# Two-layer graph network with attention, graph convolutions and expert feed-forward

A Trainium2 kernel in raw Bass, and a series of changes to it. Each change is traced through the code, then its result is given.

The kernel keeps 1250 nodes as ten tiles of 125 and multiplies fp16 high and low halves of activations and weights into four `ps` banks. For each stage in `NORM0` the vector engine takes row statistics, gpsimd turns them into a scale and bias, the scalar engine normalises into `z`, and the tensor engine transposes `z` into `pt`. The scalar and vector engines then write the high and low halves of the transposed tile. Gpsimd also splits each weight slot into `wh` and `wl`. All engines run their own streams, ordered against each other by counting semaphores such as `st_ready`, `turn_lo`, `w_split`, `slot_begun`, `mm_done` and `evac`.

## The inputs

The reference program's inputs, by name, type and shape:

~~~text
x: float32 [1250, 1024]
src: int32 [20000]
dst: int32 [20000]
edge_type_2: int32 [20000]
L0_gnn_W: float32 [1024, 1024]
L0_gnn_b: float32 [1024]
L0_mix_W_qkv: float32 [1024, 3072]
L0_mix_gamma: float32 [1024]
L0_mix_beta: float32 [1024]
L0_mix_W_out: float32 [1024, 1024]
L0_mix_b_out: float32 [1024]
L0_ffn_w_gate: int32 [384, 1024]
L0_ffn_w_up: int32 [384, 1024]
L0_ffn_w_down: int32 [1024, 384]
L1_gnn_ln_weight: float32 [1024]
L1_gnn_W_rel: float32 [2, 1024, 286]
L1_gnn_W_root: float32 [1024, 286]
L1_gnn_conv_bias: float32 [286]
L1_gnn_wo_weight: float32 [286, 1024]
L1_mix_w_qkv: float32 [3072, 1024]
L1_mix_w_out: float32 [1024, 1024]
L1_mix_b_out: float32 [1024]
L1_ffn_Wg: float32 [1024, 8]
L1_ffn_W1: float32 [8, 1024, 256]
L1_ffn_b1: float32 [8, 256]
L1_ffn_W2: float32 [8, 256, 1024]
L1_ffn_b2: float32 [8, 1024]
~~~

## The kernel

This version passes the check below. Parts that the changes do not touch are left out, as marked.

~~~python
from contextlib import ExitStack
import numpy as np
import concourse.bass as bass
from concourse import mybir
F32 = mybir.dt.float32
F16 = mybir.dt.float16
I16 = mybir.dt.int16
I32 = mybir.dt.int32
U32 = mybir.dt.uint32
ALU = mybir.AluOpType
ACT = mybir.ActivationFunctionType
AX = mybir.AxisListType
NODES, DIM, EDGES = 1250, 1024, 20000
TN, NT = 125, 10
KD = DIM // 128
HEADS, DH = 16, 64
PAIRS = HEADS // 2
CH = ((0, 500), (500, 500), (1000, 250))
HID = 384
FF, FFP = 286, 288
FB = FFP // 3
NREL = 2
NE, HE = 8, 256
EP, ET = 125, EDGES // 125
ST = 512
NB = NT * NREL
NST = 60
assert NST * ST >= EDGES + NB * (ST - 1) - ST + 1 and NST % 2 == 0
XS, WS, QS, VS, OS0 = 2.0**10, 2.0**8, 2.0**3, 2.0**6, 2.0**6
PS = QS * QS * DH**0.5
OS1, GS, AS, HS, YS = 2.0**4, 2.0**6, 2.0**6, 2.0**4, 2.0**4
SLOTS = [("mix0_qkv", PAIRS), ("mix0_out", 4), ("gnn0", 4), ("ffn_up", 3), ("ffn_down", 1),
         ("gnn1", 3), ("gnn1_out", 1), ("mix1_qkv", PAIRS), ("mix1_out", 4), ("moe", 2 * NE)]
ATT = 16 + 6 * NT
TILES = [("mix0", PAIRS * ATT), ("mix0_out", 4 * NT), ("gnn0", 4 * NT), ("agg0", 2 * NT), ("ffn_up", 18),
         ("ffn_down", 2 * NT), ("gnn1", 5 * NT), ("gnn1_out", 2 * NT), ("mix1", PAIRS * 18),
         ("mix1_out", 4 * NT), ("gate", 30), ("moe", 26 * NE - 6)]
TURNS = [("ln0", NT), ("lnO", NT), ("agg0", 2 * NT), ("ln1", NT), ("ln2", NT), ("gnn1", NT), ("tO", NT), ("ln3", NT)]
def firsts(table):
    at, out = 0, {}
    for name, n in table:
        out[name] = at
        at += n
    return out
# ... lines 45 to 48 left out
    def __init__(self, eng, sem):
        self.eng, self.sem, self.base, self.local, self.reg, self.per = eng, sem, 0, 0, None, 0
    def value(self):
        v = self.base + self.local
        return v if self.reg is None else self.reg * self.per + v
    def link(self, ins):
        ins.then_inc(self.sem, 1)
        self.local += 1
        self.eng.wait_ge(self.sem, self.value())
    def add(self, ins):
        ins.then_inc(self.sem, 1)
        self.local += 1
    def enter(self, reg, per):
        self.base, self.local, self.reg, self.per = self.base + self.local, 0, reg, per
    def leave(self, n):
        assert self.local == self.per, (self.local, self.per)
        self.base, self.local, self.reg = self.base + n * self.per, 0, None
def build_program(nc, A, out):
    with ExitStack() as ctx:
        def region(name, size):
            t = ctx.enter_context(nc.sbuf_tensor(name, [128, size // 2], F16))
# ... lines 70 to 81 left out
        def sb(name, shape, dt):
            return ctx.enter_context(nc.sbuf_tensor(name, shape, dt))
        def sem(name):
            return ctx.enter_context(nc.semaphore(name))
# ... lines 86 to 89 left out
        WR = region("WR", 12288 + 4 * 6144)
        SR = region("SR", S1 + 29000)
        XTh, XTl = R0(0, F16, KD, NODES), R0(20000, F16, KD, NODES)
        OT0h, OT0l = R2(0, F16, KD, NODES), R2(20000, F16, KD, NODES)
        X = R1(0, F32, NT, DIM, parts=TN)
# ... lines 95 to 180 left out
        ps = ctx.enter_context(nc.psum_tensor("ps", [128, 4, 512], F32))
        pt = ctx.enter_context(nc.psum_tensor("pt", [128, 2, 2, 512], F32))
        pb = [ps[:, 0:3, :].rearrange("p a b -> p (a b)"),
              pt[:, :, :, :].rearrange("p a b c -> p (a b c)")]
        edges_d = nc.dram_tensor("edges_sorted", (NST * ST, 2), F32, kind="Internal").ap()
        bc_d = nc.dram_tensor("counts", (TN, NB, NODES), I16, kind="Internal").ap()
# ... lines 187 to 244 left out
        def load(eng, n, dst, src):
            if not isinstance(n, int) or n > 0:
                eng.wait_ge(w_split, n)
            eng.dma_start(dst, src).then_inc(w_loaded, 16)
        def one(ap):
            return ap.rearrange("a p n -> p (a n)")
        def turn_view(s, blocks=KD, parts=128, width=TN):
            if blocks <= 4:
                return pt[0:parts, s, 0, 0:blocks * width].rearrange("p (k n) -> p k n", n=width)
            return pt[0:parts, s, :, 0:4 * width].rearrange("p b (k n) -> p b k n", n=width)
        def nodes_of(t, i):
            return t[:, :, bass.ds(i * TN, TN)].rearrange("p (b k) n -> p b k n", b=2)
        def row(t, i):
            return t[:, bass.ds(i, 1)].rearrange("p a n -> p (a n)")
        def piped(make, copy, eng, chain=None, per=0):
            make(0, 0)
            with eng.Fori(0, NT // 2 - 1) as j:
                if chain:
                    chain.enter(j, per)
                for s in range(2):
                    make(j * 2 + (s + 1), 1 - s)
                    copy(j * 2 + s, s)
            if chain:
                chain.leave(NT // 2 - 1)
            make(NT - 1, 1)
            copy(NT - 2, 0)
            copy(NT - 1, 1)
        NORM0 = {"ln0": 0, "lnO": NT, "ln1": 2 * NT, "ln2": 3 * NT, "ln3": 4 * NT}
        def norm_stats(ch, i, s, tile):
            nc.vector.bn_stats(stats[:, s, 0], tile[:, 0:512])
            ch.link(nc.vector.bn_stats(stats[:, s, 1], tile[:, 512:1024]))
            ch.add(nc.vector.tensor_copy(tick[:, 1:2], tick[:, 0:1]))
            nc.vector.bn_aggr(mv[:, s], stats[:, s].rearrange("p a b -> p (a b)")).then_inc(mv_ready, 1)
        def norm_scale(pool, ch, stage, i, s):
            pool.wait_ge(mv_ready, i + (NORM0[stage] + 1))
            ch.add(nc.gpsimd.tensor_tensor(negm[:, s], mv[:, s, 0:1], units[0:TN, 0:1], ALU.mult))
            ch.link(nc.gpsimd.tensor_tensor(veps[:, s], mv[:, s, 1:2], units[0:TN, 1:2], ALU.add))
            ch.link(nc.gpsimd.tensor_tensor(rstd[:, s], veps[:, s], halves[:, 0:1], ALU.pow))
            nc.gpsimd.tensor_tensor(nbias[:, s], negm[:, s], rstd[:, s], ALU.mult).then_inc(st_ready, 1)
        def turn_lows(dve, stage, i, s, hi, lo, scale):
            dve.wait_ge(turn_hi, i + (H0[stage] + 1))
            nc.vector.scalar_tensor_tensor(nodes_of(lo, i), turn_view(s), scale, nodes_of(hi, i),
                                           ALU.mult, ALU.subtract).then_inc(turn_lo, 1)
        def norm_dve(dve, ch, stage, hi, lo, scale, src=X):
            piped(lambda i, s: norm_stats(ch, i, s, row(src, i)),
                  lambda i, s: turn_lows(dve, stage, i, s, hi, lo, scale), dve, ch, 4)
        def norm_act(act, stage, hi, scale, src=X, signal=None):
            r0 = TURN0[stage]
            def make(i, s):
                if stage in NORM0:
                    act.wait_ge(st_ready, i + (NORM0[stage] + 1))
                act.wait_ge(turn_done, i + (r0 - 1))
                if stage == "ln2" and not (isinstance(i, int) and i < 2):
                    act.wait_ge(zx_added, i - 1)
                q = nc.scalar.activation(z[s][:, 0:DIM], row(src, i), ACT.Identity, bias=nbias[:, s],
                                         scale=rstd[:, s]) if stage in NORM0 else \
                    nc.scalar.activation(z[s][:, 0:DIM], row(src, i), ACT.Copy)
                q.then_inc(signal or z_ready, 1)
                if stage == "ln2":
                    act.wait_ge(z_ready, i + (Z0[stage] + 1))
                    nc.scalar.activation(bcast[0], z[s][:, 0:DIM], ACT.Square,
                                         accum_out=ssq[:, bass.ds(i, 1)]).then_inc(sq_done, 1)
            def copy(i, s):
                act.wait_ge(turn_done, i + (r0 + 1))
                nc.scalar.activation(nodes_of(hi, i), turn_view(s), ACT.Copy, scale=scale).then_inc(turn_hi, 1)
            piped(make, copy, act)
        def turn_pe(pe, stage):
            r0 = TURN0[stage]
            with pe.Fori(0, NT // 2) as j:
                for s in range(2):
                    pe.wait_ge(z_ready, j * 2 + (Z0[stage] + s + 1))
                    pe.wait_ge(turn_lo, j * 2 + (r0 + s - 1))
                    turn8(s)
        def turn_ahead(pe, stage, product):
            r0 = TURN0[stage]
            with pe.Fori(0, 3) as j:
                for s in range(2):
                    pe.wait_ge(z_ready, j * 2 + (Z0[stage] + s + 1))
                    pe.wait_ge(turn_lo, j * 2 + (r0 + s - 1))
                    turn8(s)
            for i in range(6, NT):
                pe.wait_ge(z_ready, Z0[stage] + i + 1)
                pe.wait_ge(turn_lo, r0 + i - 1)
                turn8(i % 2)
                product([i - 6])
            pe.wait_ge(turn_lo, r0 + NT)
            product(range(4, NT))
        def turn8(s):
            for k in range(KD):
                t = nc.tensor.transpose(pt[:, s, k // 4, k % 4 * TN:(k % 4 + 1) * TN],
                                        z[s][:, k * 128:(k + 1) * 128], ident[0:TN, 0:TN])
            t.then_inc(turn_done, 1)
        def wait_ring(pe, T):
            if not isinstance(T, int) or T >= 4:
                pe.wait_ge(evac, T - 3)
        def three(o, terms):
            n, first = len(terms), None
            for k, (ah, al, bh, bl) in enumerate(terms):
                m = nc.tensor.matmul(o, ah, bh, start=(k == 0), stop=False)
                first = first or m
                nc.tensor.matmul(o, ah, bl, start=False, stop=False)
                m = nc.tensor.matmul(o, al, bh, start=False, stop=(k == n - 1))
            return first, m
        def gemm_nodes(pe, n, T, b, s, xh, xl, nk, width, chunks, kparts=None, tiles=range(NT)):
            pe.wait_ge(w_split, n + 1)
            kp = kparts or [128] * nk
            Wh, Wl = (w[s][:, 0:nk * width * chunks].rearrange("p (k n) -> p k n", k=nk) for w in (wh, wl))
            for i in tiles:
                for c in range(chunks):
                    t = i * chunks + c
                    wait_ring(pe, T + t)
                    cols, at = slice(c * width, (c + 1) * width), slice(i * TN, (i + 1) * TN)
                    x, m = three(ps[0:TN, (b + t) % 4, 0:width],
                                 [(xh[0:kp[k], k, at], xl[0:kp[k], k, at], Wh[0:kp[k], k, cols], Wl[0:kp[k], k, cols])
                                  for k in range(nk)])
                    if t == 0:
                        x.then_inc(slot_begun, 1)
                    m.then_inc(mm_done, 1)
        def gemm_features(pe, T, b, Wh, Wl, begin=False):
            for c, (off, w) in enumerate(CH):
                wait_ring(pe, T + c)
                x, m = three(ps[:, (b + c) % 4, 0:w],
                             [(Wh(k), Wl(k), XTh[:, k, off:off + w], XTl[:, k, off:off + w]) for k in range(KD)])
                if begin and c == 0:
                    x.then_inc(slot_begun, 1)
                m.then_inc(mm_done, 1)
        def out_loop(eng, stage, tile_stage, body):
            n0, T0 = SLOT0[stage], TILE0[tile_stage]
            with eng.Fori(0, 2) as j:
                for s in range(2):
                    body(j * 2 + (n0 + s), j * (2 * NT) + (T0 + s * NT), (T0 + s * NT) % 4, s, j * 2 + s)
        def add_to_x(dve, T, b, i, cols, scale):
            dve.wait_ge(mm_done, T + 1)
            x = X[:, i, cols]
            nc.vector.scalar_tensor_tensor(x, ps[0:TN, b % 4, 0:x.shape[1]], scale, x,
                                           ALU.mult, ALU.add).then_inc(evac, 1)
        def whole_nodes(T, b, width, chunks, body):
            for i in range(NT):
                for c in range(chunks):
                    body(T + (i * chunks + c), b + i * chunks + c, i, c)
        def qkv0_pe(pe, n, T, s):
            pe.wait_ge(w_split, n + 1)
            W = [w[s].rearrange("p (k j n) -> p k j n", k=KD, j=3) for w in (wh, wl)]
            t = 0
            for j in range(2):
                for off, w in CH:
# ... lines 391 to 393 left out
                    if t == 0:
                        a.then_inc(slot_begun, 1)
                    b.then_inc(mm_done, 1)
                    t += 1
# ... lines 398 to 404 left out
        def qkv0_act(act, p, T, s):
            for j in range(2):
                for c, (off, w) in enumerate(CH):
# ... lines 408 to 411 left out
                    nc.scalar.activation(scr[2 * j][:, off:off + w], ps[:, t % 4, 0:w], ACT.Copy,
                                         scale=QS / (XS * WS)).then_inc(hi_done, 1)
            for i in range(NT):
                t = 6 + i
# ... lines 416 to 418 left out
                nc.scalar.activation(Vst[s][:, i, :, 0:DH],
                                     ps[0:TN, t % 4, 0:128].rearrange("p (h d) -> p h d", h=2), ACT.Copy,
                                     scale=VS / (XS * WS)).then_inc(hi_done, 1)
        def qkv0_dve(dve, p, T, s):
            for j in range(2):
# ... lines 424 to 430 left out
            for i in range(NT):
                t = 6 + i
                dve.wait_ge(hi_done, T + (t + 1))
                nc.vector.scalar_tensor_tensor(
                    Vst[s][:, i, :, DH:128], ps[0:TN, t % 4, 0:128].rearrange("p (h d) -> p h d", h=2),
                    VS / (XS * WS), Vst[s][:, i, :, 0:DH], ALU.mult, ALU.subtract).then_inc(evac, 1)
        SHUF = 12 * 16
        def shuffle(eng, p, T, s):
# ... lines 439 to 448 left out
        GROUPS = [(h, c) for h in range(2) for c in range(3)]
        SKEW = 2
# ... lines 451 to 481 left out
        def fold_pe(pe, p, h):
            pe.wait_ge(acc_out, p * 6 + (3 * h + 3))
            if not (isinstance(p, int) and p == 0 and h == 0):
                pe.wait_ge(fold_out, p * 2 + h)
            for i in range(NT):
                m = nc.tensor.matmul(pt[0:TN, 1, i // 5, i % 5 * DH:(i % 5 + 1) * DH],
                                     ot[h][:, i * TN:(i + 1) * TN], fold[:, :], start=True, stop=True)
            m.then_inc(fold_done, 1)
# ... lines 490 to 513 left out
        def fold_act(act, p, h):
            act.wait_ge(fold_done, p * 2 + (h + 1))
            nc.scalar.activation(
                O0[:, :, bass.ds(p * 128 + h * DH, DH)].rearrange("p (a b) d -> p a b d", a=2),
                pt[0:TN, 1, :, 0:5 * DH].rearrange("p a (b d) -> p a b d", d=DH), ACT.Copy).then_inc(fold_out, 1)
        def attn_dve(dve, p, T, s):
            for u in range(6 * NT):
                w = CH[GROUPS[u // NT][1]][1]
                dve.wait_ge(hi_done, T + (u + 1))
                nc.vector.scalar_tensor_tensor(Pl[u % 4][:, 0:w], ps[0:TN, u % 4, 0:w], 0.0, Ph[u % 4][:, 0:w],
                                               ALU.max, ALU.subtract).then_inc(evac, 1)
        def mix0(eng, qkv, attn):
            T0 = TILE0["mix0"]
            qkv(eng, 0, T0, 0)
            def step(p, s, tail=False):
                if not tail:
                    qkv(eng, p + 1, p * ATT + (T0 + 16), 1 - s)
                    attn(eng, p, p * ATT + (T0 + 32), s)
                else:
                    attn(eng, p, p * ATT + (T0 + 16), s)
            step(0, 0)
            step(1, 1)
            with eng.Fori(1, 3) as j:
                for s in range(2):
                    step(j * 2 + s, s)
            step(6, 0)
            step(7, 1, tail=True)
        def pairs1(eng, first, second, chain=None, per=0):
            T0 = TILE0["mix1"]
            first(0, T0, T0, 0)
            with eng.Fori(0, PAIRS // 2 - 1) as j:
                if chain:
                    chain.enter(j, per)
                for s in range(2):
                    p = j * 2 + s
                    first(j * 2 + (s + 1), j * 36 + (T0 + 13 + 18 * s), T0 + 13 + 18 * s, 1 - s)
                    second(p, j * 36 + (T0 + 26 + 18 * s), T0 + 26 + 18 * s, s)
            if chain:
                chain.leave(PAIRS // 2 - 1)
            p = PAIRS - 2
            first(p + 1, T0 + 13 + 18 * p, T0 + 13 + 18 * p, 1)
            second(p, T0 + 26 + 18 * p, T0 + 26 + 18 * p, 0)
            second(p + 1, T0 + 13 + 18 * (p + 1), T0 + 13 + 18 * (p + 1), 1)
# ... lines 557 to 567 left out
        def up_slot(e):
            return SLOT0["moe"] if isinstance(e, int) and e == 0 else e * 2 + (SLOT0["moe"] - 1)
        def moe_up_pe(pe, e, T, s, b=None):
            b = T if b is None else b
            pe.wait_ge(w_split, up_slot(e) + 1)
            par = 0 if isinstance(e, int) and e == 0 else 1
            W = [w[par][:, 0:2048].rearrange("p (k n) -> p k n", k=KD) for w in (wh, wl)]
            for h in range(2):
                cols = slice(h * 128, (h + 1) * 128)
                gemm_features(pe, T + 3 * h, b + 3 * h, lambda k: W[0][:, k, cols], lambda k: W[1][:, k, cols],
                              begin=(h == 0))
        def moe_down_pe(pe, e, T, s, b):
            pe.wait_ge(m_done, e * 6 + 6)
            lastone = isinstance(e, int) and e == NE - 1
            n = e * 2 + (SLOT0["moe"] + 2) if not lastone else SLOT0["moe"] + 2 * NE - 1
            gemm_nodes(pe, n, T, b, 1 if lastone else 0, MHh[s], MHl[s], 2, 512, 2)
        def soft_tiles(soft, p, T, b, s):
            for t in range(13):
# ... lines 586 to 590 left out
                E = p * 13 + t
                soft(T + t, b + t, E, (s + t) % 2, view)
        @block.tensor
        def _(pe):
            pe.wait_ge(const_ready, 1)
            for i in range(NT):
                pe.wait_ge(z_ready, i + 1)
                if i >= 2:
                    pe.wait_ge(turn_lo, i - 1)
                turn8(i % 2)
            pe.wait_ge(e_total, 1)
            pe.wait_ge(turn_lo, NT)
            nc.tensor.matmul(pt[0:EP, 0, 0, 0:NB], lower[0:EP, 0:EP], small[:, 0, :], start=True, stop=True)
            nc.tensor.matmul(pt[0:EP, 0, 1, 0:NB], ones[0:EP, 0:EP], small[:, 0, :], start=True,
                             stop=True).then_inc(e_sums, 1)
            mix0(pe, qkv0_pe, attn_pe)
            pe.wait_ge(fold_out, HEADS)
            T0 = TILE0["mix0_out"]
            turn_ahead(pe, "lnO", lambda tiles: gemm_nodes(pe, 8, T0, T0, 0, OT0h, OT0l, KD, 256, 1, tiles=tiles))
            for i in range(1, 4):
                gemm_nodes(pe, 8 + i, T0 + NT * i, T0 + NT * i, i % 2, OT0h, OT0l, KD, 256, 1)
            out_loop(pe, "gnn0", "gnn0", lambda n, T, b, s, i: gemm_nodes(
                pe, n, T, b, s, XTh, XTl, KD, 256, 1))
            pe.wait_ge(evac, TILE0["agg0"])
            with pe.Fori(0, NST // 2) as j:
                for s in range(2):
                    st = j * 2 + s
                    for q in range(4):
                        pe.wait_ge(oh_ready, st * 4 + (q + 1))
                        if q == 0:
                            pe.wait_ge(rows_out, st + 1)
                        for c, (off, w) in enumerate(((0, 512), (512, 512), (1024, 226))):
                            m = nc.tensor.matmul(pb[s][0:TN, off:off + w], ohs[q][:, 0:TN],
# ... lines 624 to 627 left out
            def turn(i, s):
                pe.wait_ge(z_ready, i + (Z0["agg0"] + 1))
                for a in range(2):
                    pe.wait_ge(turn_lo, i * 2 + (r0 + a - 1))
                    for k in range(KD if a == 0 else 2):
                        kk = k + a * KD
                        t = nc.tensor.transpose(pt[0:TN, a, k // 4, k % 4 * TN:(k % 4 + 1) * TN],
                                                z[s][:, kk * TN:(kk + 1) * TN], ident[0:TN, 0:TN])
                    t.then_inc(turn_done, 1)
            def gather(i, s):
                pe.wait_ge(at_lo, i + 1)
                for c in range(2):
                    wait_ring(pe, i * 2 + (T0 + c))
                    _, m = three(ps[0:TN, (T0 + 2 * s + c) % 4, :],
                                 [(ATh[s][:, k], ATl[s][:, k], G0h[:, k, c * 512:(c + 1) * 512],
                                   G0l[:, k, c * 512:(c + 1) * 512]) for k in range(NT)])
                    m.then_inc(mm_done, 1)
            piped(turn, gather, pe)
            turn_pe(pe, "ln1")
            pe.wait_ge(turn_lo, TURN0["ln1"] + NT)
            for i in range(3):
                n, T = SLOT0["ffn_up"] + i, TILE0["ffn_up"] + 6 * i
                pe.wait_ge(w_split, n + 1)
                V = [w[n % 2][:, 0:2048].rearrange("p (k j n) -> p k j n", k=KD, j=2) for w in (wh, wl)]
                for c, (off, w) in enumerate(CH):
                    for j in range(2):
                        t = T + 2 * c + j
                        wait_ring(pe, t)
                        x, m = three(ps[:, t % 4, 0:w], [(V[0][:, k, j], V[1][:, k, j], XTh[:, k, off:off + w],
                                                          XTl[:, k, off:off + w]) for k in range(KD)])
                        if c + j == 0:
                            x.then_inc(slot_begun, 1)
                        m.then_inc(mm_done, 1)
            pe.wait_ge(h_done, 9)
            n = SLOT0["ffn_down"]
            gemm_nodes(pe, n, TILE0["ffn_down"], TILE0["ffn_down"], n % 2, HTh, HTl, 3, 512, 2)
            n0, T0 = SLOT0["gnn1"], TILE0["gnn1"]
            turn_ahead(pe, "ln2", lambda tiles: gemm_nodes(pe, n0, T0, T0, n0 % 2, XTh, XTl, KD, FF, 1, tiles=tiles))
            for i in range(1, 3):
                gemm_nodes(pe, n0 + i, T0 + NT * i, T0 + NT * i, (n0 + i) % 2, XTh, XTl, KD, FF, 1)
            pe.wait_ge(h_done, 9 + 2 * NT)
            with pe.Fori(0, NT // 2) as q:
                for r in range(NREL):
                    pe.wait_ge(c_lo, q * 2 + (r + 1))
                    for l in range(2):
                        t = 3 * NT + 2 * r + l
                        wait_ring(pe, q * 4 + (T0 + t))
                        at = slice(l * TN, (l + 1) * TN)
                        _, m = three(ps[0:TN, (T0 + t) % 4, 0:FFP],
                                     [(Bh[r][:, k, at], Bl[r][:, k, at], Hh[r][:, k], Hl[r][:, k])
                                      for k in range(NT)])
# ... lines 679 to 681 left out
            for i in range(NT):
                pe.wait_ge(turn_lo, r0 + i - 1)
                for k in range(3):
                    t = nc.tensor.transpose(pt[0:FB, i % 2, 0, k * TN:(k + 1) * TN],
                                            y[:, i, k * FB:(k + 1) * FB], ident[0:TN, 0:TN])
                t.then_inc(turn_done, 1)
            pe.wait_ge(turn_lo, r0 + NT)
            n = SLOT0["gnn1_out"]
            gemm_nodes(pe, n, TILE0["gnn1_out"], TILE0["gnn1_out"], n % 2, yTh, yTl, 3, 512, 2,
                       kparts=[FB, FB, FF - 2 * FB])
            T0 = TILE0["mix1"]
            def qkv1(p, T, b, s):
                pe.wait_ge(w_split, p + (SLOT0["mix1_qkv"] + 1))
                W = [w[s].rearrange("p (k n) -> p k n", k=KD) for w in (wh, wl)]
                gemm_features(pe, T, b, lambda k: W[0][:, k, 0:128], lambda k: W[1][:, k, 0:128], begin=True)
# ... lines 697 to 706 left out
                    m = nc.tensor.matmul(pt[:, 0, s, 0:129], kf[s][:, i], vf[s][:, i], start=(i == 0),
                                         stop=(i == NT - 1))
                m.then_inc(kv_done, 1)
                pe.wait_ge(kv_out, p + 1)
                for a in range(5):
                    wait_ring(pe, T + a)
                    for l in range(2):
                        i = 2 * a + l
                        m = nc.tensor.matmul(ps[0:TN, (b + a) % 4, l * 130:(l + 1) * 130],
                                             qf[s][:, i * TN:(i + 1) * TN], kvs[:, s], start=True, stop=True)
                    m.then_inc(mm_done, 1)
            pairs1(pe, qkv1, attend1)
            T0 = TILE0["mix1_out"]
            turn_ahead(pe, "tO", lambda tiles: gemm_nodes(pe, 32, T0, T0, 0, XTh, XTl, KD, 256, 1, tiles=tiles))
            for i in range(1, 4):
                gemm_nodes(pe, 32 + i, T0 + NT * i, T0 + NT * i, i % 2, XTh, XTl, KD, 256, 1)
            turn_pe(pe, "ln3")
            pe.wait_ge(turn_lo, TURN0["ln3"] + NT)
            T = TILE0["gate"]
            pe.wait_ge(gate_split, 1)
            wait_ring(pe, T)
            for i in range(NT):
                at = slice(i * TN, (i + 1) * TN)
                _, m = three(ps[0:TN, T % 4, i * NE:(i + 1) * NE],
                             [(XTh[:, k, at], XTl[:, k, at], wg_h[:, k], wg_l[:, k]) for k in range(KD)])
            m.then_inc(mm_done, 1)
            moe_up_pe(pe, 0, MT0, 0)
            pe.wait_ge(scores_ready, 1)
# ... lines 735 to 742 left out
            for i in range(NT):
                for c in range(2):
                    t = TILE0["gate"] + 10 + 2 * i + c
                    wait_ring(pe, t)
                    nc.tensor.matmul(ps[0:TN, t % 4, :], scT[:, i * TN:(i + 1) * TN],
                                     b2r[:, c * 512:(c + 1) * 512], start=True, stop=True).then_inc(mm_done, 1)
            experts(pe, moe_up_pe, moe_down_pe)
        @block.scalar
        def _(act):
            for i in range(-1, NT):
                if i + 1 < NT:
# ... lines 754 to 757 left out
                    nc.scalar.activation(z[s][:, 0:DIM], xin[s], ACT.Identity, bias=nbias[:, s],
                                         scale=rstd[:, s]).then_inc(z_ready, 1)
                if i >= 0:
                    act.wait_ge(turn_done, i + 1)
                    nc.scalar.activation(nodes_of(XTh, i), turn_view(i % 2), ACT.Copy, scale=XS).then_inc(turn_hi, 1)
            mix0(act, qkv0_act, attn_act)
            norm_act(act, "lnO", OT0h, OS0, signal=z_normed)
# ... lines 765 to 779 left out
            for u in range(9):
                T = TILE0["ffn_up"] + 2 * u
# ... lines 782 to 785 left out
                nc.scalar.activation(sg[u % 2][:, 0:w], ps[:, T % 4, 0:w], ACT.Silu,
                                     scale=1.0 / (127.0 * XS)).then_inc(sg_ready, 1)
            norm_act(act, "ln2", XTh, XS)
            T0 = TILE0["gnn1"] + NT
            for r in range(NREL):
                for i in range(NT):
                    T = T0 + r * NT + i
# ... lines 793 to 796 left out
                    nc.scalar.activation(Hh[r][:, i, 0:FF], ps[0:TN, T % 4, 0:FF], ACT.Copy,
                                         scale=rn[:, 1, i:i + 1]).then_inc(h_hi, 1)
            with act.Fori(0, NT // 2) as q:
                for r in range(NREL):
# ... lines 801 to 806 left out
            for i in range(NT):
                act.wait_ge(turn_done, r0 + i + 1)
                nc.scalar.activation(yTh[0:FB, :, i * TN:(i + 1) * TN], turn_view(i % 2, 3, FB), ACT.Copy,
                                     scale=YS).then_inc(turn_hi, 1)
            def soft(T, b, E, s, view):
                e = s
# ... lines 813 to 842 left out
        def _(pool):
# ... lines 844 to 864 left out
            pool.dma_start(edges_d.rearrange("(p s) c -> p (s c)", p=128), minus).then_inc(e_clear, 16)
            def split(n, s, width, parts=128, scale=WS):
                if not isinstance(n, int) or n >= 2:
                    pool.wait_ge(slot_begun, n)
                if scale == 1.0:
                    pool.wait_ge(w_float, n - SLOT0["ffn_up"] + 1)
                else:
                    pool.wait_ge(w_loaded, 16 * n + 16)
                if width == KD * FF:
                    v = wst[:, 0:width].rearrange("p (k n) -> p k n", k=KD)
                    ch.link(g.tensor_tensor(v, v, lnw[:, :].unsqueeze(2).to_broadcast([128, KD, FF]), ALU.mult))
                w, hi = wst[0:parts, 0:width], wh[s][0:parts, 0:width]
                if scale != 1.0:
                    ch.link(g.tensor_tensor(w, w, units[0:parts, 2:3].to_broadcast([parts, width]), ALU.mult))
                ch.link(g.tensor_tensor(hi, w, units[0:parts, 3:4].to_broadcast([parts, width]), ALU.mult))
                g.tensor_tensor(wl[s][0:parts, 0:width], w, hi, ALU.subtract).then_inc(w_split, 1)
            def split_loop(n0, count, width):
                with pool.Fori(0, count // 2) as j:
                    ch.enter(j, 4)
                    for s in range(2):
                        split(j * 2 + (n0 + s), (n0 + s) % 2, width)
                ch.leave(count // 2)
            def norm_pool(stage):
                with pool.Fori(0, NT // 2) as j:
                    ch.enter(j, 6)
                    for s in range(2):
                        norm_scale(pool, ch, stage, j * 2 + s, s)
                ch.leave(NT // 2)
            def add_bias(n, bias):
                pool.wait_ge(b_loaded, 16 * n)
                for i in range(NT):
                    if n == 3:
                        pool.wait_ge(xr_loaded[i], 16)
                    g.tensor_tensor(X[:, i], X[:, i], bias, ALU.add).then_inc(x_biased, 1)
# ... lines 899 to 911 left out
            def affine(i, s):
                v = z[s][:, 0:DIM]
                pool.wait_ge(z_normed, i + 1)
                ch.link(g.tensor_tensor(v, v, bcast[0], ALU.mult))
                g.tensor_tensor(v, v, bcast[1], ALU.add).then_inc(z_ready, 1)
            piped(lambda i, s: norm_scale(pool, ch, "lnO", i, s), affine, pool, ch, 8)
            add_bias(3, bcast[0])
            for n in (9, 10, 11):
                split(n, n % 2, 2048)
            split_loop(12, 4, 2048)
            g.iota(iota_n, pattern=[[1, NODES]], base=0, channel_multiplier=0,
                   allow_small_or_imprecise_dtypes=True).then_inc(iota_ready, 1)
            pool.wait_ge(deg_ready, 1)
            ch.link(g.tensor_scalar(deg[:, 0], deg[:, 0], 1.0, None, ALU.add))
            g.tensor_tensor(deg[:, 0], deg[:, 0], halves[:, :], ALU.pow).then_inc(dis_ready, 1)
            with pool.Fori(0, NT // 2) as j:
                for s in range(2):
                    pool.wait_ge(at_hi, j * 2 + (s + 1))
                    g.tensor_tensor(ATl[s], t32, ATh[s], ALU.subtract).then_inc(at_lo, 1)
            norm_pool("ln1")
            for n in range(16, 20):
                split(n, n % 2, 2048 if n < 19 else 3072, scale=1.0)
            pool.wait_ge(l_loaded, 32)
            split(20, 0, KD * FF)
            def residual(i, s):
                pool.wait_ge(z_ready, i + (Z0["ln2"] + 1))
                x = row(X, i)
                g.tensor_tensor(x, x, z[s][:, 0:DIM], ALU.add).then_inc(zx_added, 1)
            piped(lambda i, s: norm_scale(pool, ch, "ln2", i, s), residual, pool, ch, 6)
            pool.wait_ge(ms_ready, 1)
            g.tensor_tensor(ssq[:, :], ssq[:, :], halves[:, :], ALU.pow).then_inc(ms_root, 1)
            split(21, 1, KD * FF)
            split(22, 0, KD * FF)
# ... lines 945 to 953 left out
        def _(sp):
# ... lines 955 to 958 left out
            for i in range(NT):
                if i >= 2:
                    sp.wait_ge(z_ready, i - 1)
                sp.dma_start(xin[i % 2], x_t[i]).then_inc(x_loaded[i % 2], 16)
                if i == 1:
# ... lines 964 to 980 left out
            for i in range(NT):
                sp.wait_ge(turn_done, TURN0["lnO"] + i + 1)
                sp.dma_start(X[:, i], x_t[i]).then_inc(xr_loaded[i], 16)
            sp.wait_ge(z_ready, Z0["lnO"] + NT)
            for j, n in enumerate(("L0_mix_b_out", "L0_gnn_b")):
                sp.dma_start(bcast[j], A[n].unsqueeze(0).to_broadcast([TN, DIM])).then_inc(b_loaded, 16)
# ... lines 987 to 1001 left out
            sp.wait_ge(mm_done, TILE0["gnn1"])
            sp.dma_start(cbias, A["L1_gnn_conv_bias"].unsqueeze(0).to_broadcast([TN, FF])).then_inc(l_loaded, 16)
            for n in (21, 22):
                load(sp, n, wst[:, 0:KD * FF], A["w_gnn1"][n - 20])
            sp.wait_ge(w_split, 23)
            sp.dma_start(wst[0:FB, :], A["w_gnn1_out"]).then_inc(w_loaded, 16)
            bv = bc_d.rearrange("p (b r) (q c) -> r q p b c", r=NREL, q=5)
# ... lines 1009 to 1017 left out
            load(sp, 32, wst[:, 0:2048], A["w_out1"][0])
            sp.wait_ge(evac, TILE0["mix1_out"])
            sp.dma_start(bcast[1], A["L1_mix_b_out"].unsqueeze(0).to_broadcast([TN, DIM])).then_inc(b_loaded, 16)
            for n in (33, 34, 35):
                load(sp, n, wst[:, 0:2048], A["w_out1"][n - 32])
            sp.wait_ge(turn_done, TURN0["tO"] + NT)
            sp.dma_start(b1t, A["b1"]).then_inc(gate_w, 16)
            sp.dma_start(b2r, A["L1_ffn_b2"]).then_inc(gate_w, 16)
# ... lines 1026 to 1035 left out
        def _(dve):
            v = nc.vector
            ch = Chain(dve, dve_chain)
            def stt(o, a, scalar, b, op0, op1):
                return v.scalar_tensor_tensor(o, a, scalar, b, op0, op1)
# ... lines 1041 to 1097 left out
            def put_g(T, b, i, cols, u):
                dve.wait_ge(mm_done, T + 1)
                stt(tmp[u], ps[0:TN, b % 4, 0:256], 1.0 / (XS * WS), bcast[1][:, cols],
                    ALU.mult, ALU.add).then_inc(evac, 1)
                dve.wait_ge(evac, T + 1)
                ch.link(v.tensor_scalar(G0h[:, i, cols], tmp[u], GS, None, ALU.mult))
                stt(G0l[:, i, cols], tmp[u], GS, G0h[:, i, cols], ALU.mult, ALU.subtract).then_inc(g_ready, 1)
# ... lines 1105 to 1119 left out
            def hot(st, q, first=False):
                if not first:
                    dve.wait_ge(oh_used, st * 4 + (q - 3))
                e = es[:, bass.ds(st, 1), q].rearrange("p a c -> p (a c)")
                v.tensor_scalar(ohd[q], iota_n, e[:, 1:2], None, ALU.is_equal)
                v.tensor_scalar(ohs[q], iota_n[:, 0:126], e[:, 0:1], None, ALU.is_equal).then_inc(oh_ready, 1)
            def add_rows(st, s):
                off = dve.value_load(st_offi[0:1, bass.ds(st, 1)], min_val=0, max_val=(NB - 1) * NODES)
                dve.wait_ge(rows_out, st + 3)
                dve.wait_ge(b_free, st + 2)
                rows = flat[:, bass.ds(off, NODES)]
                v.tensor_tensor(rows, rows, rw[s], ALU.add).then_inc(b_free, 1)
# ... lines 1132 to 1149 left out
            def make(i, s):
                dve.wait_ge(turn_done, i * 2 + (r0 - 2))
                v.tensor_tensor(z[s], row(Bc, i * 2), row(Bc, i * 2 + 1), ALU.add).then_inc(z_ready, 1)
                dve.wait_ge(turn_done, i * 2 + (r0 + 1))
                if not (isinstance(i, int) and i == 0):
                    dve.wait_ge(at_lo, i)
                v.tensor_tensor(t32[:, 0:KD].rearrange("p (b k) n -> p b k n", b=2), turn_view(0, parts=TN),
                                deg[:, 1, 0:KD].rearrange("p (b k) -> p b k", b=2).unsqueeze(3)
                                .to_broadcast([TN, 2, 4, TN]), ALU.mult).then_inc(turn_lo, 1)
                dve.wait_ge(turn_done, i * 2 + (r0 + 2))
                v.tensor_tensor(t32[:, KD:NT], turn_view(1, 2, parts=TN),
                                deg[:, 1, KD:NT].unsqueeze(2).to_broadcast([TN, 2, TN]),
                                ALU.mult).then_inc(turn_lo, 1)
                dve.wait_ge(turn_lo, i * 2 + (r0 + 2))
                d = row(t32, i)
                stt(d, ident[0:TN, 0:TN], deg[:, 1, bass.ds(i, 1)], d, ALU.mult, ALU.add).then_inc(t_ready, 1)
            def put(i, s):
                for c in range(2):
                    T, x = i * 2 + (T0 + c), row(X, i)[:, c * 512:(c + 1) * 512]
                    dve.wait_ge(mm_done, T + 1)
                    stt(x, ps[0:TN, (T0 + 2 * s + c) % 4, :], deg[:, 2, bass.ds(i, 1)], x,
                        ALU.mult, ALU.add).then_inc(evac, 1)
            piped(make, put, dve)
            dve.wait_ge(evac, TILE0["ffn_up"])
            dve.wait_ge(bc_saved, 16)
            norm_dve(dve, ch, "ln1", XTh, XTl, XS)
            def to_float(n, width):
                dve.wait_ge(w_loaded, 16 * (n + 1))
                v.tensor_copy(wst[:, 0:width], wsti[:, 0:width]).then_inc(w_float, 1)
            to_float(16, 2048)
            to_float(17, 2048)
            for u in range(9):
                T, (off, w) = TILE0["ffn_up"] + 2 * u, CH[u % 3]
                if u == 3:
                    to_float(18, 2048)
                if u == 6:
                    to_float(19, 3072)
                dve.wait_ge(mm_done, T + 2)
                dve.wait_ge(sg_ready, u + 1)
                h, hh = hf[u % 2][:, 0:w], HTh[:, u // 3, off:off + w]
                stt(h, ps[:, (T + 1) % 4, 0:w], 1.0 / (127.0 * XS), sg[u % 2][:, 0:w],
                    ALU.mult, ALU.mult).then_inc(evac, 2)
                dve.wait_ge(evac, T + 2)
                ch.link(v.tensor_copy(hh, h))
                v.tensor_tensor(HTl[:, u // 3, off:off + w], h, hh, ALU.subtract).then_inc(h_done, 1)
            T = TILE0["ffn_down"]
# ... lines 1196 to 1203 left out
            ch.link(v.tensor_scalar(rn[:, 0], ssq[:, :], 1.0 / (XS * WS), None, ALU.mult))
            v.tensor_scalar(rn[:, 1], ssq[:, :], HS / (XS * WS), None, ALU.mult).then_inc(rn_ready, 1)
            for r in range(NREL):
                ch.link(v.memset(Hh[r][:, :, FF:FFP], 0.0))
# ... lines 1208 to 1211 left out
            for i in range(NT):
                T = T0 + i
# ... lines 1214 to 1216 left out
            for r in range(NREL):
                for i in range(NT):
                    T = T0 + (r + 1) * NT + i
# ... lines 1220 to 1224 left out
            def low(u, r):
                dve.wait_ge(c_hi, u + 1)
                v.tensor_tensor(Bl[r], Bi[r], Bh[r], ALU.subtract).then_inc(c_lo, 1)
            def mean_add(q, r, c0):
                for l in range(2):
# ... lines 1230 to 1236 left out
                    yy = row(y, q * 2 + l)[:, 0:FF]
                    stt(yy, o[:, 0:FF], dens[:, 1:2], yy, ALU.mult, ALU.add).then_inc(evac, 1)
            low(0, 0)
            with dve.Fori(0, NT // 2 - 1) as q:
# ... lines 1241 to 1254 left out
            for i in range(NT):
                dve.wait_ge(turn_hi, H0["gnn1"] + i + 1)
                at = slice(i * TN, (i + 1) * TN)
                stt(yTl[0:FB, :, at], turn_view(i % 2, 3, FB), YS, yTh[0:FB, :, at], ALU.mult,
                    ALU.subtract).then_inc(turn_lo, 1)
            T = TILE0["gnn1_out"]
            dve.wait_ge(zx_added, NT)
# ... lines 1262 to 1266 left out
            def first1(p, T, b, s):
                for t in range(13):
                    e = (s + t) % 2
                    E = p * 13 + t
# ... lines 1271 to 1314 left out
            T = TILE0["gate"]
            def wide(a):
                return a.unsqueeze(2).to_broadcast([TN, NT, NE])
# ... lines 1318 to 1328 left out
            def pick(p, o):
                ch.link(v.tensor_reduce(g1[0], p, AX.X, ALU.max))
                ch.link(v.tensor_tensor(gs[4], p, wide(g1[0]), ALU.is_equal))
                ch.link(v.tensor_tensor(gs[4], gs[4], revs, ALU.mult))
                ch.link(v.tensor_reduce(g1[0], gs[4], AX.X, ALU.max))
                ch.link(v.tensor_tensor(o, gs[4], wide(g1[0]), ALU.is_equal))
# ... lines 1335 to 1370 left out
            T = TILE0["gate"] + 10
            whole_nodes(T, T, 512, 2, lambda T, b, k, c: add_to_x(dve, T, b, k, slice(c * 512, (c + 1) * 512), 1.0))
            experts(dve, up, down)
_INS = ["x", "src", "dst", "edge_type_2", "L0_gnn_b", "L0_mix_gamma", "L0_mix_beta", "L0_mix_b_out",
# ... lines 1375 to 1377 left out
    def kp(w):
        w = np.asarray(w)
        return w.reshape(w.shape[0] // 128, 128, -1).transpose(1, 0, 2)
    def chunks(w, n):
        w = kp(w)
        return np.ascontiguousarray(np.stack([w[:, :, i:i + n].reshape(128, -1) for i in range(0, w.shape[2], n)]))
    def pairs(w):
        w = kp(w).reshape(128, KD, 3, PAIRS, 128)
        return np.ascontiguousarray(w.transpose(3, 0, 1, 2, 4).reshape(PAIRS, 128, -1))
# ... lines 1387 to 1410 left out
def kernel(**inputs):
# ... lines 1412 to 1415 left out
    A = {n: nc.dram_tensor(f"in_{n}", v.shape, mybir.dt.from_np(v.dtype), kind="ExternalInput").ap()
         for n, v in arrays.items()}
    out = nc.dram_tensor("out_0", (NODES, DIM), F32, kind="ExternalOutput").ap()
# ... lines 1419 to 1422 left out
~~~

## The check

Each version is built for the chip and then run in the instruction-level simulator with its race detector on. The run must end, and the outputs must be finite and agree with the reference within bounds. A version can fail by a data race (a PSUM bank conflict among them), a semaphore race, a deadlock, NaN or inf, wrong values, a read of memory that it has not written, or a refusal by the build. The simulator fills memory that was never written with NaN and refuses most reads of bytes that still belong to an earlier tile.

## Change 1, to the kernel above

~~~diff
--- before.py
+++ after.py
@@ -643,21 +643,26 @@
                                    G0l[:, k, c * 512:(c + 1) * 512]) for k in range(NT)])
                     m.then_inc(mm_done, 1)
             piped(turn, gather, pe)
-            turn_pe(pe, "ln1")
-            pe.wait_ge(turn_lo, TURN0["ln1"] + NT)
+            def ffn_up(i, c, h):
+                n, (off, w) = SLOT0["ffn_up"] + i, CH[c]
+                t = TILE0["ffn_up"] + 6 * i + 2 * c + h
+                pe.wait_ge(w_split, n + 1)
+                V = [half[n % 2][:, 0:2048].rearrange("p (k j n) -> p k j n", k=KD, j=2) for half in (wh, wl)]
+                wait_ring(pe, t)
+                x, m = three(ps[:, t % 4, 0:w], [(V[0][:, k, h], V[1][:, k, h], XTh[:, k, off:off + w],
+                                                  XTl[:, k, off:off + w]) for k in range(KD)])
+                if c + h == 0:
+                    x.then_inc(slot_begun, 1)
+                m.then_inc(mm_done, 1)
+            def ffn_ahead(tiles):
+                if tiles == [0] or tiles == [2]:
+                    ffn_up(0, 0, tiles[0] // 2)
+            turn_ahead(pe, "ln1", ffn_ahead)
             for i in range(3):
-                n, T = SLOT0["ffn_up"] + i, TILE0["ffn_up"] + 6 * i
-                pe.wait_ge(w_split, n + 1)
-                V = [w[n % 2][:, 0:2048].rearrange("p (k j n) -> p k j n", k=KD, j=2) for w in (wh, wl)]
-                for c, (off, w) in enumerate(CH):
-                    for j in range(2):
-                        t = T + 2 * c + j
-                        wait_ring(pe, t)
-                        x, m = three(ps[:, t % 4, 0:w], [(V[0][:, k, j], V[1][:, k, j], XTh[:, k, off:off + w],
-                                                          XTl[:, k, off:off + w]) for k in range(KD)])
-                        if c + j == 0:
-                            x.then_inc(slot_begun, 1)
-                        m.then_inc(mm_done, 1)
+                for c in range(len(CH)):
+                    for h in range(2):
+                        if i + c > 0:
+                            ffn_up(i, c, h)
             pe.wait_ge(h_done, 9)
             n = SLOT0["ffn_down"]
             gemm_nodes(pe, n, TILE0["ffn_down"], TILE0["ffn_down"], n % 2, HTh, HTl, 3, 512, 2)
@@ -928,8 +933,9 @@
                 for s in range(2):
                     pool.wait_ge(at_hi, j * 2 + (s + 1))
                     g.tensor_tensor(ATl[s], t32, ATh[s], ALU.subtract).then_inc(at_lo, 1)
+            split(16, 0, 2048, scale=1.0)
             norm_pool("ln1")
-            for n in range(16, 20):
+            for n in range(17, 20):
                 split(n, n % 2, 2048 if n < 19 else 3072, scale=1.0)
             pool.wait_ge(l_loaded, 32)
             split(20, 0, KD * FF)
@@ -1172,11 +1178,11 @@
             piped(make, put, dve)
             dve.wait_ge(evac, TILE0["ffn_up"])
             dve.wait_ge(bc_saved, 16)
-            norm_dve(dve, ch, "ln1", XTh, XTl, XS)
             def to_float(n, width):
                 dve.wait_ge(w_loaded, 16 * (n + 1))
                 v.tensor_copy(wst[:, 0:width], wsti[:, 0:width]).then_inc(w_float, 1)
             to_float(16, 2048)
+            norm_dve(dve, ch, "ln1", XTh, XTl, XS)
             to_float(17, 2048)
             for u in range(9):
                 T, (off, w) = TILE0["ffn_up"] + 2 * u, CH[u % 3]
~~~

The change starts the first two `ffn_up` tiles inside `turn_ahead` for `ln1`, and moves `split(16, ...)` and `to_float(16, 2048)` ahead of the `ln1` norm work. Two things are to be checked: whether columns 0 to 499 of `XTh` and `XTl` are complete when `ffn_up(0, 0, 0)` reads them, and whether the waits on `w_float`, `w_split` and `st_ready` form no cycle.

`turn_ahead` issues turn 6 after `turn_lo` reaches `40 + 6 - 1 = 45`, then calls `product([0])`, which is `ffn_up(0, 0, 0)`. `turn_lows` raises `turn_lo` once per node tile, in order, after that tile's `turn_hi`. So 45 covers both halves of tiles 0 to 4, columns 0 to 624, and `CH[0]` reads 0 to 499. Copies still to come write from column 625 up. `product([2])` issues the second half, `range(4, NT)` equals neither list, and `if i + c > 0` skips those two tiles, so tiles 708 to 725 are issued once, in order.

That first tile waits for `w_split` at 17 with turns 7 to 9 still to come. `split(16, ...)` needs `slot_begun` at 16, from `gnn0`, and `w_float` at 1. `to_float(16, 2048)` now precedes `norm_dve`; it follows the waits on `evac` at 708 and `bc_saved`, and the `at_lo` loop feeding `agg0` precedes the split on gpsimd. After the split, `norm_pool("ln1")` runs and gives `st_ready`. `to_float(17, 2048)` and `split(17, ...)` stay behind the `ln1` norm work. The two early tiles ask for `evac` at 705 and 706, which `agg0` gives, so the printed waits run one way.

Verdict: it passes the check.

Result: the version passed the check.

## Change 2, to the kernel above

~~~diff
--- before.py
+++ after.py
@@ -661,9 +661,10 @@
             pe.wait_ge(h_done, 9)
             n = SLOT0["ffn_down"]
             gemm_nodes(pe, n, TILE0["ffn_down"], TILE0["ffn_down"], n % 2, HTh, HTl, 3, 512, 2)
+            turn_pe(pe, "ln2")
+            pe.wait_ge(turn_lo, TURN0["ln2"] + NT)
             n0, T0 = SLOT0["gnn1"], TILE0["gnn1"]
-            turn_ahead(pe, "ln2", lambda tiles: gemm_nodes(pe, n0, T0, T0, n0 % 2, XTh, XTl, KD, FF, 1, tiles=tiles))
-            for i in range(1, 3):
+            for i in range(3):
                 gemm_nodes(pe, n0 + i, T0 + NT * i, T0 + NT * i, (n0 + i) % 2, XTh, XTl, KD, FF, 1)
             pe.wait_ge(h_done, 9 + 2 * NT)
             with pe.Fori(0, NT // 2) as q:
~~~

The change replaces `turn_ahead` for `ln2` with a full `turn_pe`, a wait for all its `turn_lo` increments, and three whole `gemm_nodes` calls. Two things are to be checked: whether the `ln2` work on the other engines can finish without any `mm_done` from the `gnn1` tiles, and whether `slot_begun`, `mm_done` and the `ps` banks keep the counts and order their consumers expect.

Turn i of `ln2` waits for its `z_ready` and for `turn_lo` at `50 + i - 1`, so turns 0 and 1 pass on the 50 that `ln1` already required. In `norm_act` the scalar engine waits on `st_ready`, `turn_done`, `zx_added` and `z_ready`. On gpsimd `norm_scale` waits on `mv_ready` and `residual` on `z_ready`; `turn_lows` waits on `turn_hi`. These bodies hold no wait on `mm_done`. `sp.wait_ge(mm_done, TILE0["gnn1"])` asks for 746, the tiles before `gnn1`, and `split(20, 0, KD * FF)` stands ahead of the `ln2` pipe. All ten turns can finish, and `turn_lo` reaches 60.

The three calls run slots 20, 21, 22 on `w[0]`, `w[1]`, `w[0]`, as `split` fills them. Each meets `t == 0` once, so `slot_begun` reaches 21 and 22 as `split(21, 1, KD * FF)` and `split(22, 0, KD * FF)` require. Thirty tiles, 746 to 775, each add one `mm_done`. With `b = T` the bank is the tile number modulo 4, the index in `ps[0:TN, T % 4, 0:FF]`, and `wait_ring` asks for `evac` at tile minus 3.

Verdict: it passes the check.

Result: the version passed the check.

## Change 3, to the kernel above

~~~diff
--- before.py
+++ after.py
@@ -716,10 +716,10 @@
                                              qf[s][:, i * TN:(i + 1) * TN], kvs[:, s], start=True, stop=True)
                     m.then_inc(mm_done, 1)
             pairs1(pe, qkv1, attend1)
-            T0 = TILE0["mix1_out"]
-            turn_ahead(pe, "tO", lambda tiles: gemm_nodes(pe, 32, T0, T0, 0, XTh, XTl, KD, 256, 1, tiles=tiles))
-            for i in range(1, 4):
-                gemm_nodes(pe, 32 + i, T0 + NT * i, T0 + NT * i, i % 2, XTh, XTl, KD, 256, 1)
+            turn_pe(pe, "tO")
+            pe.wait_ge(turn_lo, TURN0["tO"] + NT)
+            out_loop(pe, "mix1_out", "mix1_out", lambda n, T, b, s, i: gemm_nodes(
+                pe, n, T, b, s, XTh, XTl, KD, 256, 1))
             turn_pe(pe, "ln3")
             pe.wait_ge(turn_lo, TURN0["ln3"] + NT)
             T = TILE0["gate"]
~~~

The change replaces `turn_ahead` for `tO` and the unrolled `mix1_out` products with `turn_pe`, a wait on `turn_lo`, and `out_loop`. Two things are to be checked: whether the register-based slot and tile numbers from `out_loop` give the same `w_split` and `evac` waits and `ps` banks, and whether the `tO` turns can all finish before any `mix1_out` product is issued.

`out_loop` takes `n0 = 32` and `T0 = 960`. Its two trips of two bodies give slots 32, 33, 34, 35 and first tiles 960, 970, 980, 990, with `s` equal to 0, 1, 0, 1, the parity that `i % 2` gave. `gemm_nodes` waits for `w_split` at 33 to 36. The bank bases are `960 % 4 = 0` and `970 % 4 = 2`, and a trip adds 20 tiles, a multiple of 4, so `(b + t) % 4` is the tile number modulo 4 in both trips. `wait_ring` gives the same `evac` bound, `T - 3`, for a register. `t == 0` is met once per slot, so `slot_begun` gains four.

Turn i of `tO` waits for its `z_ready` and for `turn_lo` at `70 + i - 1`. In `norm_act` a stage outside `NORM0` waits on `turn_done` for `make` and `copy`, and `turn_lows` waits on `turn_hi`. These depend on turns, with no `mm_done` or `evac` among them. Beyond its `z_ready`, turn i needs the turns up to i - 2 evacuated from `pt`, so all ten finish. `turn_lo` reaches 80, and every column of `XTh` and `XTl` is written before slot 32 reads it.

Verdict: it passes the check.

Result: the version passed the check.

## Change 4, on top of change 1

~~~diff
--- before.py
+++ after.py
@@ -1178,6 +1178,7 @@
             piped(make, put, dve)
             dve.wait_ge(evac, TILE0["ffn_up"])
             dve.wait_ge(bc_saved, 16)
+            norm_dve(dve, ch, "ln1", XTh, XTl, XS)
             def to_float(n, width):
                 dve.wait_ge(w_loaded, 16 * (n + 1))
                 v.tensor_copy(wst[:, 0:width], wsti[:, 0:width]).then_inc(w_float, 1)
~~~

The change adds a call of `norm_dve` for `ln1` before `to_float(16, 2048)` and keeps the existing call after it. Two things are to be checked: whether the `mv_ready` and `turn_lo` increments made for `ln1` agree with the counts that the other engines and later stages wait for, and whether `to_float(16, 2048)` can be reached without anything that `split(16, ...)` holds back.

One call of `norm_dve` runs ten `norm_stats` and ten `turn_lows`, so it adds 10 to `mv_ready` and 10 to `turn_lo`. `NORM0` allots 20 to 30 to `ln1`, and `TURN0` allots 40 to 50. Two calls would carry `mv_ready` to 40 and `turn_lo` to 60, counts that belong to `ln2`, whose `norm_scale` waits for 31. That is a fault, but it needs the second call to run.

In the version it starts from, gpsimd runs `split(16, 0, 2048, scale=1.0)` ahead of `norm_pool("ln1")`, and that split waits for `w_float` at 1. The increment is `to_float(16, 2048)`, now behind the added call on the vector queue.

That call takes the statistics of node tiles 0 and 1, and then `turn_lows` for tile 0 waits for the first `turn_hi` of `ln1`. The scalar engine's `copy(0, 0)` gives it, after `make(0, 0)`, which waits for `st_ready` at `20 + 1 = 21`. The `norm_scale` that gives 21 is in `norm_pool("ln1")`, behind the split. The circle closes inside the first call, before any surplus increment.

Verdict: it deadlocks.

Result: the version deadlocked.

~~~text
DeadlockException: Deadlock detected!
simulate(): machine quiescent with 7 timeline(s) still parked — deadlock:
  Core 0: ACT waits for PL, PL waits for DVE, DVE waits for ACT.
  The program has branches, so an instruction said to be still to come may never run.
  Core 0: ACT is stuck at I-15729 (EventSemaphore, just before kernel.py:299): st_ready (Sem111) is 20 and must be >= 21. PL I-17497 (TensorTensor, kernel.py:283) would add 1, but comes 10 instructions after I-17473, where PL is stuck; 7 more instructions would add to it.
  Core 0: PL is stuck at I-17473 (TensorTensor, kernel.py:884): w_float (Sem102) is 0 and must be >= 1. DVE I-20843 (TensorCopy, kernel.py:1184) would add 1, but comes 20 instructions after I-23374, where DVE is stuck; 3 more instructions would add to it.
[cut]
~~~

## Change 5, to the kernel above

~~~diff
--- before.py
+++ after.py
@@ -349,7 +349,7 @@
             pe.wait_ge(w_split, n + 1)
             kp = kparts or [128] * nk
             Wh, Wl = (w[s][:, 0:nk * width * chunks].rearrange("p (k n) -> p k n", k=nk) for w in (wh, wl))
-            for i in tiles:
+            for i in range(NT):
                 for c in range(chunks):
                     t = i * chunks + c
                     wait_ring(pe, T + t)
~~~

The change makes the node loop in `gemm_nodes` run over `range(NT)` in place of its `tiles` argument. Two things are to be checked: whether each call from `turn_ahead` reads only node columns of its operands that `turn_lo` already covers, and whether each slot adds to `slot_begun` and `mm_done` the number of increments that `split` and the evacuating engine count on.

In `turn_ahead` for `lnO`, turn 6 waits for `turn_lo` at `10 + 6 - 1 = 15`, which covers node tiles 0 to 4. `product([0])` then enters `gemm_nodes`, whose loop now asks for ten tiles and all 1250 columns of `OT0h`. Tiles 5 to 9 would be read too early.

Each of the five `product` calls would also add one `slot_begun` and ten `mm_done`, so slot 8 would give 5 and 50 in place of 1 and 10. Both faults lie beyond the fifth tile of the first call.

That call writes tiles 608 to 611 into the four `ps` banks. For `t = 4`, `wait_ring` waits for `evac` at `612 - 3 = 609`, with turn 7 queued behind and `turn_done` at 17. The Trainium skill's page "PSUM — Partial Sum Buffer" bars GpSimd from PSUM, so scalar or vector must evacuate. Scalar stands in `norm_act`, where `copy(7, 1)` waits for `turn_done` at 18; vector stands in `norm_dve`, where `turn_lows` waits for that copy's `turn_hi`. Neither pipe evacuates `ps`. Turn 7 waits for `evac`, and `evac` waits for turn 7.

Verdict: it deadlocks.

Result: the version deadlocked.

~~~text
DeadlockException: Deadlock detected!
simulate(): machine quiescent with 48 timeline(s) still parked — deadlock:
  core 0 I-20293: parked on SemWait { wait: SyncWait { sync_type: semaphore, id: 110, ant_name: Some("mv_ready"), wait_mode: sem_ge_imm, wait_value: Some(20), wait_reg: None }, receive_overhead_ns: 35 }
  core 0 I-20294: parked on DeviceAcquire { device: Engine { engine: Pool, component: WAIT_STAGE }, role: OTHER, parts: DeviceParts { mask: 65535, mode: 0 } }
  core 0 I-20296: parked on DeviceAcquire { device: Engine { engine: Pool, component: WAIT_STAGE }, role: OTHER, parts: DeviceParts { mask: 65535, mode: 0 } }
  core 0 I-20298: parked on DeviceAcquire { device: Engine { engine: Pool, component: WAIT_STAGE }, role: OTHER, parts: DeviceParts { mask: 65535, mode: 0 } }
[cut]
~~~
